# A change to a kernel

A Trainium2 kernel in raw Bass. Each change is traced through the code before it is run; then its result is given, and at the end why.

## The inputs

From the reference program:

~~~python
kernel_name = 'mk_decoder_postln_d1_seqx_r8_d5aff5'
~~~

The reference program's inputs, by name, type and shape:

~~~text
x: float32 [64, 64, 256]
ctx_2048: float32 [64, 64, 256]
mask_1xSxS2_ff0: float32 [1, 64, 64]
L0_attn_qkv: float32 [256, 768]
L0_attn_o_proj: float32 [256, 256]
L0_attn_gamma: float32 [256]
L0_attn_beta: float32 [256]
L0_xattn_Wq: float32 [256, 2048]
L0_xattn_bq: float32 [2048]
L0_xattn_Wk: float32 [256, 512]
L0_xattn_bk: float32 [512]
L0_xattn_Wv: float32 [256, 512]
L0_xattn_bv: float32 [512]
L0_xattn_Wo: float32 [2048, 256]
L0_xattn_qn_w: float32 [128]
L0_xattn_kn_w: float32 [128]
L0_ffn_gate_w: float32 [64, 256]
L0_ffn_gu_w: float32 [64, 128, 256]
L0_ffn_dp_w: float32 [64, 256, 64]
L0_ffn_sh_gate_w: float32 [64, 256]
L0_ffn_sh_up_w: float32 [64, 256]
L0_ffn_sh_down_w: float32 [256, 64]
L0_ffn_sh_gate1_w: float32 [1, 256]
~~~

## The kernel

This version passes the check below. Parts that the changes do not touch are left out, as marked.

~~~python
from collections import namedtuple
from contextlib import ExitStack
import concourse.bass as bass
from concourse import mybir
F32 = mybir.dt.float32
F32R = mybir.dt.float32r
BF16 = mybir.dt.bfloat16
I32 = mybir.dt.int32
U32 = mybir.dt.uint32
ALU = mybir.AluOpType
ACT = mybir.ActivationFunctionType
AX = mybir.AxisListType
P = 128
B, S, D = 64, 64, 256
# ... lines 15 to 20 left out
EXPERTS, INNER, TOP_K = 64, 64, 8
EPAIRS = EXPERTS // 2 + 1
GROUP = 3
GROUPS = EPAIRS // GROUP
# ... lines 25 to 36 left out
SHARED_STEPS = N // (2 * P)
SPARSE_STEPS = (N * TOP_K // P + EXPERTS) // 2
STEPS = SHARED_STEPS + SPARSE_STEPS
GU_W = EPAIRS * 512 + 256
DP_W = 2 * EPAIRS * D
# ... lines 42 to 50 left out
def decoder(nc, x, ctx, mask, qkv, o_proj, gamma, beta, wq, bq, wk, bk, wv, bv, wo, qn_w, kn_w, router, gate_up,
# ... lines 52 to 68 left out
    with ExitStack() as place:
        dp = place.enter_context(nc.sbuf_tensor("dp", [P, DP_W], F32))
# ... lines 71 to 75 left out
    attention_phase(nc, attention, x, ctx, mask, qkv, o_proj, gamma, beta, wq, bq, wk, bk, wv, bv, wo, qn_w, kn_w,
                    router, x1_d, slot_d, row_d, meta_d, place_d, first_d, bound_d, count, jump, gate_up, down, gu, dp,
# ... lines 78 to 82 left out
    expert_phase(nc, expert, combine, out, slot_d, row_d, meta_d, y_d, shared_d, place_d, first_d, bound_d, count, jump, w8, gu, dp,
# ... lines 84 to 109 left out
def attention_phase(nc, sig, x, ctx, mask, qkv, o_proj, gamma, beta, wq, bq, wk, bk, wv, bv, wo, qn_w, kn_w, router,
                    x1_d, slot_d, row_d, meta_d, place_d, first_d, bound_d, count, jump, gate_up, down, gu, dp,
                    places, rows, slot_of, weights, scattered, xrow):
    with ExitStack() as stack:
        def sb(name, shape, dt=F32):
            return stack.enter_context(nc.sbuf_tensor(name, shape, dt))
# ... lines 116 to 143 left out
        with nc.sbuf_tensor("wo_stage", [P, HEADS * D], F32) as wo_stage:
# ... lines 145 to 201 left out
        before = sb("before", [P, P], BF16)
# ... lines 203 to 221 left out
        def bank(name, n):
            return stack.enter_context(nc.psum_tensor(name, [P, n, 512], F32))
        bank_a, bank_b, bank_c, bank_d, bank_e = bank("bank_a", 2), bank("bank_b", 1), bank("bank_c", 2), \
            bank("bank_d", 2), bank("bank_e", 1)
# ... lines 226 to 265 left out
        def _(sp):
            def load_x(t):
                sp.wait_ge(sig["x_hat"], t)
                sp.dma_start(x_in[:, :], x[bass.ts(t, P), :]).then_inc(sig["x_loaded"], 16)
            def load_ctx(t):
                wait_alone(sp, sig["ctx_lo"], t, sig["sp_held"])
                sp.dma_start(ctx_in[:, :, :], ctx[:, :, bass.ts(t, P)]).then_inc(sig["ctx_loaded"], 16)
            def load_x_residual(t):
                sp.wait_ge(sig["h1_done"], t)
                sp.dma_start(x_res[:, :], x[bass.ts(t, P), :]).then_inc(sig["x_res_loaded"], 16)
            def load_x1_residual(t):
                wait_alone(sp, sig["x1_stored"], 16 * t + 16, sig["sp_held"])
                sp.wait_ge(sig["h2_done"], t)
                sp.dma_start(x1_res[:, :], x1_d[bass.ts(t, P), :]).then_inc(sig["x1_res_loaded"], 16)
            def store_x1(t):
                sp.wait_ge(sig["x1_normed"], t + 1)
                sp.dma_start(x1_d[bass.ts(t, P), :], x1[:, :]).then_inc(sig["x1_stored"], 16)
            def store_row(tile):
# ... lines 284 to 288 left out
                sp.dma_start(row_d[bass.ts(t, P), :], xrow[slot][:, :])\
                    .then_inc(sig[f"row_stored{slot}"], 16)
            def store_meta(t):
                wait_alone(sp, sig["slots_kept"], t + 1, sig["sp_held"])
                sp.wait_ge(sig["route_w"], t + 1)
                sp.dma_start(meta_d[bass.ts(t, P), :], meta[:, :]).then_inc(sig["meta_stored"], 16)
            def load_down():
# ... lines 296 to 300 left out
                own = dp[0:INNER, :].rearrange("p (g a h n) -> p g a h n", g=GROUPS, a=GROUP, h=2)
                for g in range(GROUPS):
                    for h in range(2):
                        sp.dma_start(own[:, g, :, h, :],
                                     down[g, h * INNER:(h + 1) * INNER, :].rearrange("p (a n) -> p a n", a=GROUP))\
                          .then_inc(weights["dp_in"], 16)
                sp.dma_start(dp[INNER:P, 8 * D:9 * D], down[GROUPS - 1, 0:INNER, 2 * D:3 * D])\
# ... lines 308 to 325 left out
            def clear(t):
# ... lines 327 to 330 left out
                elif pages_left:
                    rows = slot_d[bass.ds(FAR_ROW + (t - FAR_FROM) * (FAR_CHUNK * P), FAR_CHUNK * P), :]
# ... lines 333 to 387 left out
        def _(pool):
# ... lines 389 to 468 left out
            def scatter(tile, k):
# ... lines 470 to 475 left out
                nc.gpsimd.indirect_dma_start(
                    out=slot_d[:, :],
                    out_offset=bass.IndirectOffsetOnAxis(ap=xrow[slot][:, SLOT8 + k:SLOT8 + k + 1].bitcast(U32), axis=0),
# ... lines 479 to 512 left out
        def _(pe):
            def transpose_in(target, source):
                for c in range(C):
                    last = nc.tensor.transpose(target[:, c * P:(c + 1) * P], source[:, c * P:(c + 1) * P],
                                               identity[:, :])
                return last
            def product(target, left, right):
                for n, (a, b) in enumerate(PASSES):
                    for c in range(C):
                        last = nc.tensor.matmul(target, left[a][:, c, :], right(b, c), start=(n == 0 and c == 0),
                                                stop=(n == len(PASSES) - 1 and c == C - 1))
                return last
# ... lines 525 to 537 left out
            def self_score(t):
                pe.wait_ge(sig["ut_copied"], t + 1)
                for c in range(C):
                    last = nc.tensor.matmul(bank_a[:, 1, 0:P], ut[:, c, :], xn_t[:, c, :], start=(c == 0),
                                            stop=(c == C - 1))
                last.then_inc(sig["self_scored"], 1)
# ... lines 544 to 578 left out
            def query_transpose(t, n):
# ... lines 580 to 585 left out
                for h in range(half):
                    last = nc.tensor.transpose(bank_c[:, h // 4, (h % 4) * P:(h % 4 + 1) * P], q2s[:, n * half + h, :],
                                               identity[:, :])
                last.then_inc(sig["q_transposed"], 1)
            def key_transpose(t):
# ... lines 591 to 595 left out
                for g in range(KV):
                    last = nc.tensor.transpose(bank_e[:, 0, g * P:(g + 1) * P], k2s[:, g, :], identity[:, :])
                last.then_inc(sig["k_transposed"], 1)
            def cross_score(t):
                pe.wait_ge(sig["kt_copied"], t + 1)
                pe.wait_ge(sig["qt_copied"], 2 * t + 2)
                for n in range(2):
                    for p in range(PAIRS):
                        last = nc.tensor.matmul(bank_c[:, n, p * S:(p + 1) * S],
                                                q2t[:, n, 2 * p:2 * p + 2, :].rearrange("p h s -> p (h s)"),
                                                k2t[:, p // 2, n * S:(n + 1) * S], start=True, stop=True)
                    last.then_inc(sig["scored"], 1)
            def cross_probs_transpose(t):
                pe.wait_ge(sig["cross_probs"], t + 1)
                pe.wait_ge(sig["h2_done"], t)
                for p in range(PAIRS):
                    last = nc.tensor.transpose(bank_d[:, p // 4, (p % 4) * P:(p % 4 + 1) * P],
                                               s2[:, p, :, :].rearrange("p a b -> p (a b)"), identity[:, :])
                last.then_inc(sig["cross_pt"], 1)
            def cross_attend(t, m):
# ... lines 616 to 620 left out
                for g in range(2 * m, 2 * m + 2):
                    for n in range(2):
                        last = nc.tensor.matmul(bank_d[:, n, (g % 2) * 256:(g % 2 + 1) * 256],
                                                v2[n * S:(n + 1) * S, g, :], p2t[n * S:(n + 1) * S, 2 * g:2 * g + 2, :],
                                                start=True, stop=True)
                last.then_inc(sig["cross_out"], 1)
            def cross_output(t):
# ... lines 628 to 630 left out
                for n, (a, b) in enumerate(PASSES):
                    for h in range(HEADS):
                        last = nc.tensor.matmul(bank_d[:, 0, 0:D], o2t[a][:, h, :], wo_w[b][:, h, :],
                                                start=(n == 0 and h == 0),
                                                stop=(n == len(PASSES) - 1 and h == HEADS - 1))
                last.then_inc(sig["cross_proj"], 1)
# ... lines 637 to 642 left out
            def route_score(t):
                pe.wait_ge(sig["x2t_copied"], t + 1)
                for c in range(C):
                    last = nc.tensor.matmul(bank_r[:, 0:EXPERTS + 1], x2t[:, c, :], router_w[:, c, :],
                                            start=(c == 0), stop=(c == C - 1))
                last.then_inc(sig["routed"], 1)
# ... lines 649 to 681 left out
            def weight_products():
# ... lines 683 to 685 left out
                for n, home in enumerate(homes):
                    for j in range(C):
                        for c in range(C):
                            last = nc.tensor.transpose(home[:, j * D + c * P:j * D + (c + 1) * P],
                                                       parts[:, c, n * D + j * P:n * D + (j + 1) * P], identity[:, :])
                    last.then_inc(sig["w_turned"], 1)
# ... lines 692 to 694 left out
                for c in range(C):
                    for first, left, right in ((0, turned[0], turned[1]), (D, turned[2], o_w)):
                        for j in range(C):
                            last = nc.tensor.matmul(bank_c[:, c, first:first + D], left[:, j, c * P:(c + 1) * P],
                                                    right[:, j, :], start=(j == 0), stop=(j == C - 1))
                last.then_inc(sig["gh_made"], 1)
# ... lines 701 to 704 left out
        def _(act):
            def copy(done, target, source, start, count):
                act.wait_ge(sig[start], count)
                nc.scalar.activation(target, source, ACT.Copy).then_inc(sig[done], 1)
# ... lines 709 to 714 left out
            def square_queries(t, g):
                act.wait_ge(sig["q_biased"], 4 * t + g + 1)
                for h in range(4 * g, 4 * g + 4):
                    last = nc.scalar.activation(q2s[:, h, :], q2[:, h, :], ACT.Square, accum_out=q2_ss[:, h:h + 1])
                last.then_inc(sig["q_sumsq"], 1)
            def square_keys(t):
                act.wait_ge(sig["k_biased"], t + 1)
                for g in range(KV):
                    last = nc.scalar.activation(k2s[:, g, :], k2[:, g, :], ACT.Square, accum_out=k2_ss[:, g:g + 1])
                last.then_inc(sig["k_sumsq"], 1)
# ... lines 725 to 750 left out
            def copy_keys(t):
# ... lines 752 to 754 left out
                nc.scalar.activation(flat(k2t[:, :, :]), bank_e[:, 0, :], ACT.Copy, scale=key_scale[:, :])\
# ... lines 756 to 805 left out
            for n, (home, source) in enumerate(zip(turned_weights, (bank_d[:, 0, :], bank_d[:, 1, :], bank_b[:, 0, :]))):
                copy("w_copied", home, source, "w_turned", n + 1)
# ... lines 808 to 810 left out
        def _(dve):
# ... lines 812 to 1063 left out
            def table_depth():
# ... lines 1065 to 1071 left out
                nc.vector.tensor_scalar(scaled, expert, float(INNER), None, ALU.mult)\
# ... lines 1073 to 1075 left out
                nc.vector.tensor_scalar(by_pair, pair, -float(2 * INNER * GROUP - 1), None, ALU.mult)\
                    .then_inc(sig["row_found"], 1)
                nc.vector.tensor_scalar(by_group, group, float(2 * INNER * GROUP - GROUP), None, ALU.mult)\
# ... lines 1079 to 1083 left out
                nc.vector.scalar_tensor_tensor(rowi[:, :, 1], expert, float(INNER * GROUP), by_group,
                                               ALU.mult, ALU.add).then_inc(sig["depth"], 1)
            def table_rows():
# ... lines 1087 to 1091 left out
                nc.vector.scalar_tensor_tensor(place_of[:, :, 0], pair, 512.0 - 2 * INNER, scaled,
# ... lines 1093 to 1144 left out
                at(c, bias_keys)
                at(c, query_norm)
                at(c, query_square, 1)
                at(c, key_square)
                at(d, cross_out_low, 0)
            def ahead(i):
                if i == 0:
                    dve.wait_ge(sig["causal_made"], 1)
                elif i == 2:
                    dve.wait_ge(sig["small_loaded"], 16 * SMALL)
                    nc.vector.tensor_tensor(qn_c[:, :], qn_c[:, :], kn_c[:, :], ALU.mult)\
                        .then_inc(sig["key_scale_a"], 1)
                    dve.wait_ge(sig["key_scale_a"], 1)
                    nc.vector.tensor_scalar_mul(key_scale[:, :], qn_c[:, :], float(HD) ** -0.5)\
                        .then_inc(sig["key_scale"], 1)
            pipeline(dve, step, ahead=ahead, middle=mid_way)
            for make in (table_counts, table_whole, table_tiles):
                make()
            for k in range(6):
                table_scan(k)
            table_opened()
            for c in range(3):
                table_find(c)
            for make in (table_depth, table_rows, table_starts):
                make()
COMBINE_SIGNALS = """
shared_in rows_in0 rows_in1 rows_in2 rows_in3 rows_in4 weighed gathered chained stats moments var rstd normed constants4
 out_stored0 out_stored1 out_stored2 out_stored3
""".split()
EXPERT_SIGNALS = """
slots_in metas_in
identity_zeroed3 identity_made3 numbered
slots_numbered slots_open
x_in0 x_in1 x_in2 x_in3 x_in4 x_in5 x_in6 x_in7
x_turned x_copied gate_up_done silu_done gated inner_turned inner_copied y_ready y_copied
row_matched row_named row_bounded
y_stored0 y_stored1 y_stored2 y_stored3 y_scattered0 y_scattered1 y_scattered2 y_scattered3
slots_as_float w_matched w_kept w_summed
""".split()
def expert_phase(nc, sig, end, out, slot_d, row_d, meta_d, y_d, shared_d, place_d, first_d, bound_d, count, jump, w8, gu, dp,
                 places, rows, slot_of, weights, scattered, down):
    with ExitStack() as stack:
        def sb(name, shape, dt=F32):
            return stack.enter_context(nc.sbuf_tensor(name, shape, dt))
        LOADS = 5
        BY_PE = 4
        BY_DVE = TOP_K - BY_PE
        results = [sb(f"results{n}", [P, TOP_K, D]) for n in range(LOADS)]
        weighed = [sb(f"weighed{n}", [P, BY_PE, D]) for n in range(3)]
        total = [sb(f"total{n}", [P, D]) for n in range(4)]
        result = [sb(f"result{n}", [P, D]) for n in range(4)]
        sb("down_home_rest", [P, DP_W - (LOADS * TOP_K + 3 * BY_PE + 8) * D])
        shared_late = sb("shared_late", [P, TILES - 2 * KEPT, D])
        sb("gate_up_home_rest", [P, GU_W - (TILES - 2 * KEPT) * D])
        sb("tables_home", [P, 4 * TILE_ROWS + 6 * SPARSE_STEPS])
        stat = sb("stat", [P, 2, 6])
        mv = sb("mv", [P, 4, 2])
        ve = sb("ve", [P, 4])
        rs = sb("rs", [P, 4])
        minus_half = sb("minus_half4", [P, 1])
        identity = sb("identity3", [P, P])
        x_in = [sb(f"x_rows{n}", [P, 2, XW]) for n in range(8)]
        xt = [sb(f"x_turned{n}", [P, 2, C, P]) for n in range(2)]
        silu = [sb(f"silu{n}", [P, 2, INNER]) for n in range(2)]
        inter = [sb(f"inter{n}", [P, 2, INNER]) for n in range(2)]
        inter_t = [sb(f"inter_t{n}", [P, P]) for n in range(2)]
        y = [sb(f"y{n}", [P, 2, D]) for n in range(4)]
        beyond = sb("outside", [P, 2 * SPARSE_STEPS], U32)
        part = sb("part", [P, 1])
        column = sb("column", [P, TOP_K])
        match = [sb(f"match{n}", [P, 2, TOP_K]) for n in range(2)]
        matched = [sb(f"matched{n}", [P, 2]) for n in range(2)]
        named = [sb(f"named{n}", [P, 2], U32) for n in range(2)]
        target = [sb(f"target{n}", [P, 2], U32) for n in range(8)]
        slots = sb("slots", [P, TILES, TOP_K], U32)
        slots_f = slots[:, :, :].bitcast(F32)
        metas = sb("metas", [P, TILES // 2, 2 * EXPERTS])
        shared_kept = sb("shared_kept", [P, 2 * KEPT, D])
        w_match = sb("w_match", [P, TOP_K, EXPERTS])
        def bank(name, n):
# ... lines 1225 to 1231 stand in the diff
            order.append(("sparse", n))
            if n % 11 == 10 and n // 11 < later:
                order.append(("shared", SHARED_FIRST + n // 11))
        META_STEPS, META_TILES = (4, 16, 60, 88), TILES // 4
        steps_of = {step: s for s, step in enumerate(order)}
        def sparse(s):
            return order[s][0] == "sparse"
        def number(s):
            return order[s][1]
        def stays(s):
            return not sparse(s) and number(s) < KEPT
        def y_free(s):
            while s >= 0 and stays(s):
                s -= 4
            if s < 0:
                return None
            uses = sum(order[k][0] == order[s][0] and not stays(k) for k in range(s % 4, s + 1, 4))
            if sparse(s):
                return sig[f"y_scattered{s % 4}"], 32 * uses
            return sig[f"y_stored{s % 4}"], 16 * uses
        def results_loaded(t):
            return end[f"rows_in{t % LOADS}"], 16 * (t // LOADS + 1)
        def rows_loaded(s):
            return sig[f"x_in{s % 8}"], sum(48 if sparse(k) else 16 for k in range(s % 8, s + 1, 8))
        block = stack.enter_context(nc.Block())
        @block.sync
        def _(sp):
            def store_shared(s):
                k = number(s)
                sp.wait_ge(sig["y_copied"], s + 1)
                sp.dma_start(shared_d[2 * P * k:2 * P * (k + 1), :].rearrange("(j p) d -> p j d", p=P),
                             y[s % 4][:, :, :]).then_inc(sig[f"y_stored{s % 4}"], 16)
            def free_rows(s):
                if s >= 8:
                    sp.wait_ge(sig["x_turned"], s - 7)
                    if sparse(s):
                        sp.wait_ge(sig["y_ready"], s - 7)
                    if sparse(s - 8):
                        sp.wait_ge(sig["row_named"], number(s - 8) + 1)
                    else:
                        sp.wait_ge(sig["y_copied"], s - 7)
            def load_shared(s):
                k = number(s)
                free_rows(s)
                sp.dma_start(x_in[s % 8][:, :, :],
                             row_d[2 * P * k:2 * P * (k + 1), :].rearrange("(j p) d -> p j d", p=P))\
                  .then_inc(sig[f"x_in{s % 8}"], 16)
            regs = [sp.alloc_register(f"row_reg{n}") for n in range(4)]
            down_rows = down.rearrange("g p (a n) -> (g p a) n", a=GROUP)
            def load_sparse(s):
                free_rows(s)
                i = 2 * 2 * number(s)
                sp.reg_load(regs, rows[0:1, i:i + 4])
                done = sig[f"x_in{s % 8}"]
                for j in range(2):
                    at = sp.snap(regs[2 * j], min_val=1, max_val=SLOT_ROWS - P)
                    sp.dma_start(x_in[s % 8][:, j, :], slot_d[bass.ds(at, P), :]).then_inc(done, 16)
                at = sp.snap(regs[3], min_val=0, max_val=(GROUPS * P - INNER) * GROUP + GROUP - 1)
                sp.dma_start(dp[INNER:P, s % 8 * D:(s % 8 + 1) * D], down_rows[bass.ds(at, INNER, GROUP), :])\
                  .then_inc(done, 16)
            def load(s):
                if not sparse(s):
                    load_shared(s)
                    return
                if number(s) == 0:
                    sp.wait_ge(weights["tables_in"], 48)
                    for slot in range(2):
                        sp.wait_ge(scattered[slot], 16 * TOP_K * (TILES // 2))
                load_sparse(s)
            for s in range(8):
                load(s)
            for s in range(STEPS):
                if not sparse(s) and not stays(s):
                    store_shared(s)
                if s + 8 < STEPS:
                    load(s + 8)
                if s in META_STEPS:
                    t = META_STEPS.index(s) * META_TILES
                    rows_of = slice(t * P, (t + META_TILES) * P)
                    home = t % (2 * META_TILES)
                    if t >= 2 * META_TILES:
                        sp.wait_ge(sig["w_summed"], t - META_TILES)
                    sp.dma_start(metas[:, home:home + META_TILES, :], meta_d[rows_of, :].rearrange("(t p) e -> p t e", p=P))\
                      .then_inc(sig["metas_in"], 16)
                    sp.dma_start(slots[:, t:t + META_TILES, :], row_d[rows_of, SLOT8:SLOT8 + TOP_K].bitcast(U32)
                                 .rearrange("(t p) k -> p t k", p=P)).then_inc(sig["slots_in"], 16)
            for n in range(4):
                sp.wait_ge(sig[f"y_stored{n}"], 16 * sum(not sparse(s) and not stays(s) for s in range(n, STEPS, 4)))
            sp.wait_ge(sig["gate_up_done"], STEPS)
            for t in range(2 * KEPT, TILES, SHARED_LOAD):
                sp.dma_start(shared_late[:, t - 2 * KEPT:t - 2 * KEPT + SHARED_LOAD, :],
                             shared_d[t * P:(t + SHARED_LOAD) * P, :].rearrange("(t p) d -> p t d", p=P))\
                  .then_inc(end["shared_in"], 16)
            sp.wait_ge(sig["y_ready"], STEPS)
            for n in range(4):
                sp.wait_ge(sig[f"y_scattered{n}"], 32 * sum(sparse(s) for s in range(n, STEPS, 4)))
            def load_results(t):
                if t >= LOADS:
                    sp.wait_ge(end["chained"], BY_DVE * (t - LOADS + 1))
                    sp.wait_ge(end["gathered"], t - LOADS + 1)
                sp.dma_start(results[t % LOADS][:, 0:TOP_K, :].rearrange("p k d -> p (k d)"),
                             y_d[t * P * COLS:(t + 1) * P * COLS, :].rearrange("(p k) d -> p (k d)", k=COLS))\
                  .then_inc(end[f"rows_in{t % LOADS}"], 16)
            for t in range(TILES):
                load_results(t)
        @block.gpsimd
        def _(pool):
            nc.gpsimd.memset(identity[:, :], 0.0).then_inc(sig["identity_zeroed3"], 1)
            pool.wait_ge(sig["identity_zeroed3"], 1)
            nc.gpsimd.affine_select(out=identity[:, :], in_=identity[:, :], compare_op=ALU.not_equal, fill=1.0,
                                    base=0, pattern=[[-1, P]], channel_multiplier=1).then_inc(sig["identity_made3"], 1)
            nc.gpsimd.memset(minus_half[:, :], -0.5).then_inc(end["constants4"], 1)
            def fill(out, pattern, base, step):
                nc.gpsimd.iota(out, pattern, base=base, channel_multiplier=step,
                               allow_small_or_imprecise_dtypes=True).then_inc(sig["numbered"], 1)
            fill(part[:, :], [[0, 1]], 0, 1)
            fill(column[:, :], [[1, TOP_K]], 0, 0)
            def scatter(s):
# ... lines 1350 to 1356 stand in the diff
                        out_offset=bass.IndirectOffsetOnAxis(ap=target[n % 8][:, j:j + 1], axis=0),
                        in_=y[s % 4][:, j, :], in_offset=None, bounds_check=N * COLS - 1, oob_is_err=False)\
                        .then_inc(sig[f"y_scattered{s % 4}"], 16)
            for s in range(STEPS):
                if sparse(s):
                    scatter(s)
            for n in range(4):
                pool.wait_ge(sig[f"y_scattered{n}"], 32 * sum(sparse(s) for s in range(n, STEPS, 4)))
            def root(t):
                pool.wait_ge(end["var"], t + 1)
                nc.gpsimd.tensor_tensor(rs[:, t % 4:t % 4 + 1], ve[:, t % 4:t % 4 + 1], minus_half[:, :], ALU.pow)\
                    .then_inc(end["rstd"], 1)
            pool.wait_ge(end["constants4"], 1)
            for t in range(TILES):
                root(t)
        @block.tensor
        def _(pe):
            regs = [[pe.alloc_register(f"place_reg{n}_{m}") for m in range(3)] for n in range(3)]
            held = {}
            shared_at = (EPAIRS - 1) * 512, EXPERTS * D
            def load_places(s):
                i = 2 * 2 * number(s)
                own = regs[s % 3]
                pe.reg_load(own, places[0:1, i:i + 3])
                held[s] = (pe.snap(own[0], min_val=0, max_val=shared_at[0]),
                           pe.snap(own[1], min_val=0, max_val=shared_at[1]),
                           pe.snap(own[2], min_val=0, max_val=shared_at[0]))
            def turn_x(s):
                pe.wait_ge(*rows_loaded(s))
                if s >= 2:
                    pe.wait_ge(sig["x_copied"], s - 1)
                for j in range(2):
                    for c in range(C):
                        mm = nc.tensor.transpose(bank_x[:, s % 2, (2 * j + c) * P:(2 * j + c + 1) * P],
                                                 x_in[s % 8][:, j, c * P:(c + 1) * P], identity[:, :])
                mm.then_inc(sig["x_turned"], 1)
            def gate_and_up(s):
                if s == 0:
                    pe.wait_ge(weights["gu_in"], 16 * GROUPS)
                if sparse(s):
                    if number(s) == 0:
                        pe.wait_ge(weights["tables_in"], 48)
                    load_places(s)
                pe.wait_ge(sig["x_copied"], s + 1)
                if s >= 2:
                    pe.wait_ge(sig["gated"], s - 1)
                for j in range(2):
                    first = held[s][2 * j] if sparse(s) else shared_at[0]
                    for c in range(C):
                        w = gu[:, bass.ds(first + c * P, 512)].rearrange("p (w x) -> p w x", w=2)[:, :, 0:INNER]
                        mm = nc.tensor.matmul(bank_g[:, s % 2, j * P:(j + 1) * P], xt[s % 2][:, j, c, :], w,
                                              start=(c == 0), stop=(c == C - 1))
                mm.then_inc(sig["gate_up_done"], 1)
            def turn_inner(s):
# ... lines 1411 to 1429 stand in the diff
                if s < STEPS:
                    turn_x(s)
                if 0 <= s - 1 < STEPS:
                    gate_and_up(s - 1)
                if 0 <= s - 2 < STEPS:
                    turn_inner(s - 2)
                if 0 <= s - 3 < STEPS:
                    project(s - 3)
            def gather(t):
                pe.wait_ge(*results_loaded(t))
                if t >= 4:
                    pe.wait_ge(end["chained"], BY_DVE * (t - 4) + 1)
                sums = bank_s[:, t % 4, 0:D]
                if t == 2 * KEPT:
                    pe.wait_ge(end["shared_in"], 16 * (TILES - 2 * KEPT) // SHARED_LOAD)
                shared = shared_kept[:, t, :] if t < 2 * KEPT else shared_late[:, t - 2 * KEPT, :]
                nc.tensor.matmul(sums, identity[:, :], shared, start=True, stop=False)
                for n in range(BY_PE):
                    pe.wait_ge(end["weighed"], BY_PE * t + n + 1)
                    mm = nc.tensor.matmul(sums, identity[:, :], weighed[t % 3][:, n, :], start=False,
                                          stop=(n == BY_PE - 1))
                mm.then_inc(end["gathered"], 1)
            for t in range(TILES):
                gather(t)
        @block.scalar
        def _(act):
            def copy_x(s):
                act.wait_ge(sig["x_turned"], s + 1)
                if s >= 2:
                    act.wait_ge(sig["gate_up_done"], s - 1)
                nc.scalar.activation(xt[s % 2][:, :, :, :].rearrange("p j c n -> p (j c n)"), bank_x[:, s % 2, :],
                                     ACT.Copy).then_inc(sig["x_copied"], 1)
            def gate(s):
                act.wait_ge(sig["gate_up_done"], s + 1)
                if s >= 2:
                    act.wait_ge(sig["gated"], s - 1)
                nc.scalar.activation(silu[s % 2][:, :, :],
                                     bank_g[:, s % 2, 0:2 * P].rearrange("p (j x) -> p j x", j=2)[:, :, 0:INNER],
                                     ACT.Silu).then_inc(sig["silu_done"], 1)
            def copy_inner(s):
# ... lines 1470 to 1476 stand in the diff
                    copy_x(s)
                if 0 <= s - 1 < STEPS:
                    gate(s - 1)
                if 0 <= s - 2 < STEPS:
                    copy_inner(s - 2)
            def weigh(t):
                act.wait_ge(*results_loaded(t))
                if t >= 3:
                    act.wait_ge(end["gathered"], t - 2)
                for n in range(BY_PE):
                    nc.scalar.activation(weighed[t % 3][:, n, :], results[t % LOADS][:, BY_DVE + n, :], ACT.Copy,
                                         scale=w8[:, t, BY_DVE + n:BY_DVE + n + 1]).then_inc(end["weighed"], 1)
            def store(t):
                act.wait_ge(end["normed"], t + 1)
                act.dma_start(out[bass.ts(t, P), :], result[t % 4][:, :]).then_inc(end[f"out_stored{t % 4}"], 16)
            act.wait_ge(sig["w_summed"], TILES)
            for t in range(TILES + 4):
                if t < TILES:
                    weigh(t)
                if t >= 4:
                    store(t - 4)
            for n in range(4):
                act.wait_ge(end[f"out_stored{n}"], 16 * (TILES // 4))
        @block.vector
        def _(dve):
            def table_slots():
                dve.wait_ge(sig["numbered"], 2)
                dve.wait_ge(weights["tables_in"], 48)
                nc.vector.tensor_scalar(slot_of[:, 0, :], slot_of[:, 0, :], part[:, :], None, ALU.add)\
                    .then_inc(sig["slots_numbered"], 1)
                nc.vector.tensor_scalar(slot_of[:, 1, :], slot_of[:, 1, :], part[:, :], None, ALU.is_le)\
                    .then_inc(sig["slots_open"], 1)
                nc.vector.tensor_scalar(slot_of[:, 2, :], slot_of[:, 2, :], part[:, :], None, ALU.is_gt)\
                    .then_inc(sig["slots_open"], 1)
                dve.wait_ge(sig["slots_open"], 2)
                nc.vector.tensor_tensor(slot_of[:, 1, :], slot_of[:, 1, :], slot_of[:, 2, :], ALU.max)\
                    .then_inc(sig["slots_open"], 1)
                dve.wait_ge(sig["slots_open"], 3)
                nc.vector.tensor_scalar(beyond[:, :], slot_of[:, 1, :], float(1 << 20), None, ALU.mult)\
                    .then_inc(sig["slots_open"], 1)
            def match_row(s):
                n = number(s)
                dve.wait_ge(*rows_loaded(s))
                if n == 0:
                    dve.wait_ge(sig["slots_numbered"], 1)
                if n >= 2:
                    dve.wait_ge(sig["row_named"], n - 1)
                for j in range(2):
                    nc.vector.scalar_tensor_tensor(match[n % 2][:, j, :], x_in[s % 8][:, j, SLOT8:SLOT8 + TOP_K].bitcast(U32),
                                                   slot_of[:, 0, 2 * n + j:2 * n + j + 1], column[:, :], ALU.is_equal,
                                                   ALU.mult, accum_out=matched[n % 2][:, j:j + 1])\
                        .then_inc(sig["row_matched"], 1)
            def name_row(s):
                n = number(s)
                dve.wait_ge(sig["row_matched"], 2 * n + 2)
                nc.vector.tensor_tensor(named[n % 2][:, :], matched[n % 2][:, :], x_in[s % 8][:, :, TOK], ALU.add)\
                    .then_inc(sig["row_named"], 1)
            def bound_row(s):
                n = number(s)
                dve.wait_ge(sig["row_named"], n + 1)
                if n == 0:
                    dve.wait_ge(sig["slots_open"], 4)
                if n >= 8:
                    dve.wait_ge(*y_free(steps_of["sparse", n - 8]))
                nc.vector.scalar_tensor_tensor(target[n % 8][:, :], named[n % 2][:, :], 0xFFFF,
                                               beyond[:, 2 * n:2 * n + 2], ALU.bitwise_and, ALU.bitwise_or)\
                    .then_inc(sig["row_bounded"], 1)
            def gate_inner(s):
                dve.wait_ge(sig["silu_done"], s + 1)
                if s >= 2:
                    dve.wait_ge(sig["inner_turned"], s - 1)
                nc.vector.tensor_tensor(inter[s % 2][:, :, :], silu[s % 2][:, :, :],
                                        bank_g[:, s % 2, 0:2 * P].rearrange("p (j x) -> p j x", j=2)[:, :, INNER:],
                                        ALU.mult).then_inc(sig["gated"], 1)
            def copy_y(s):
                dve.wait_ge(sig["y_ready"], s + 1)
# ... lines 1553 to 1564 stand in the diff
            def find_weights(n):
                t, stage = n // 3, n % 3
                if n % (3 * META_TILES) == 0:
                    part_of = n // (3 * META_TILES)
                    dve.wait_ge(sig["metas_in"], 16 * (part_of + 1))
                    dve.wait_ge(sig["slots_in"], 16 * (part_of + 1))
                    own = slice(t, t + META_TILES)
                    nc.vector.tensor_copy(slots_f[:, own, :], slots[:, own, :]).then_inc(sig["slots_as_float"], 1)
                    dve.wait_ge(sig["slots_as_float"], part_of + 1)
                wide = [P, TOP_K, EXPERTS]
                if stage == 0:
                    nc.vector.tensor_tensor(w_match[:, :, :], metas[:, t % (2 * META_TILES), 0:EXPERTS].unsqueeze(1).to_broadcast(wide),
                                            slots_f[:, t, :].unsqueeze(2).to_broadcast(wide), ALU.is_equal)\
                        .then_inc(sig["w_matched"], 1)
                elif stage == 1:
                    dve.wait_ge(sig["w_matched"], t + 1)
                    nc.vector.tensor_tensor(w_match[:, :, :], w_match[:, :, :],
                                            metas[:, t % (2 * META_TILES), EXPERTS:].unsqueeze(1).to_broadcast(wide), ALU.mult)\
                        .then_inc(sig["w_kept"], 1)
                else:
                    dve.wait_ge(sig["w_kept"], t + 1)
                    nc.vector.tensor_reduce(w8[:, t, :], w_match[:, :, :], AX.X, ALU.add).then_inc(sig["w_summed"], 1)
            for s in range(STEPS + 3):
                now = s < STEPS and sparse(s)
                if now and number(s) == 0:
                    table_slots()
                if now:
                    match_row(s)
                if 0 <= s - 1 < STEPS:
                    gate_inner(s - 1)
                if now:
                    name_row(s)
                if 0 <= s - 3 < STEPS:
                    copy_y(s - 3)
                if now:
                    bound_row(s)
                n = number(s) - 24 if now else None
                if now and 0 <= n < 3 * TILES:
                    find_weights(n)
            def chain(t, k):
                if k == 0:
                    dve.wait_ge(end["gathered"], t + 1)
                    if t >= 4:
                        dve.wait_ge(end["normed"], t - 3)
                else:
                    dve.wait_ge(end["chained"], BY_DVE * t + k)
                nc.vector.scalar_tensor_tensor(total[t % 4][:, :], results[t % LOADS][:, k, :], w8[:, t, k:k + 1],
                                               total[t % 4][:, :] if k else bank_s[:, t % 4, 0:D], ALU.mult, ALU.add)\
                    .then_inc(end["chained"], 1)
            def stats(t):
                dve.wait_ge(end["chained"], BY_DVE * (t + 1))
                nc.vector.bn_stats(stat[:, t % 2, :], total[t % 4][:, :]).then_inc(end["stats"], 1)
            def moments(t):
                dve.wait_ge(end["stats"], t + 1)
                nc.vector.bn_aggr(mv[:, t % 4, :], stat[:, t % 2, :]).then_inc(end["moments"], 1)
            def spread(t):
                dve.wait_ge(end["moments"], t + 1)
                nc.vector.tensor_scalar_add(ve[:, t % 4:t % 4 + 1], mv[:, t % 4, 1:2], LN_EPS).then_inc(end["var"], 1)
            def norm(t):
                dve.wait_ge(end["rstd"], t + 1)
                if t >= 4:
                    dve.wait_ge(end[f"out_stored{t % 4}"], 16 * (t // 4))
                nc.vector.tensor_scalar(result[t % 4][:, :], total[t % 4][:, :], mv[:, t % 4, 0:1],
                                        rs[:, t % 4:t % 4 + 1], ALU.subtract, ALU.mult).then_inc(end["normed"], 1)
            dve.wait_ge(sig["w_summed"], TILES)
            for t in range(TILES + 2):
                for k in range(BY_DVE):
                    if t < TILES:
                        chain(t, k)
                    if 0 <= t - 1 < TILES:
                        if k == 0:
                            stats(t - 1)
                        elif k == 1:
                            moments(t - 1)
                        elif k == 2:
                            spread(t - 1)
                    if k == 2 and 0 <= t - 2 < TILES:
                        norm(t - 2)
def kernel(**inputs):
    import numpy as np
# ... lines 1645 to 1648 left out
    gu = np.zeros((2 * EPAIRS, 2, INNER, D), np.float32)
    gu[:EXPERTS] = of("L0_ffn_gu_w").reshape(EXPERTS, 2, INNER, D)
    gu[EXPERTS, 0] = of("L0_ffn_sh_gate_w")
    gu[EXPERTS, 1] = of("L0_ffn_sh_up_w")
    gu = gu.reshape(GROUPS, GROUP, 2, 2, INNER, C, P).transpose(0, 6, 1, 3, 5, 2, 4)
    dp = np.zeros((2 * EPAIRS, D, INNER), np.float32)
    dp[:EXPERTS] = of("L0_ffn_dp_w")
    dp[EXPERTS] = of("L0_ffn_sh_down_w")
    dp = dp.reshape(GROUPS, GROUP, 2, D, INNER).transpose(0, 2, 4, 1, 3)
# ... lines 1658 to 1660 left out
    arrays = {
# ... lines 1662 to 1667 left out
        "gate_up": gu.reshape(GROUPS, P, GROUP * 4 * P), "down": dp.reshape(GROUPS, P, GROUP * D),
# ... lines 1669 to 1677 left out
~~~

## The check

Each version is built for the chip and then run in the instruction-level simulator with its race detector on. The run must end, and the outputs must be finite and agree with the reference within bounds. A version can fail by a data race, a semaphore race, a deadlock, NaN or inf, wrong values, a read of memory that it has not written, or a refusal by the build. The simulator fills memory that was never written with NaN and refuses most reads of bytes that still belong to an earlier tile.

## Change 1, to the kernel above

~~~diff
--- before.py
+++ after.py
@@ -1225,7 +1225,7 @@
             return stack.enter_context(nc.psum_tensor(name, [P, n, 512], F32))
         with nc.psum_tensor("bank_s", [P, 4, 512], F32) as bank_s:
             pass
-        bank_x, bank_g, bank_i, bank_y = bank("bank_x", 2), bank("bank_g", 2), bank("bank_i", 2), bank("bank_y", 2)
+        bank_x, bank_g, bank_y = bank("bank_x", 2), bank("bank_g", 2), bank("bank_y", 4)
         later = SHARED_STEPS - SHARED_FIRST
         order = [("shared", k) for k in range(SHARED_FIRST)]
         for n in range(SPARSE_STEPS):
@@ -1350,7 +1350,8 @@
                 n = number(s)
                 pool.wait_ge(sig["y_copied"], s + 1)
                 pool.wait_ge(sig["row_bounded"], n + 1)
-                pool.wait_ge(sig["y_ready"], min(s + 2, STEPS))
+                if n % 3 == 0:
+                    pool.wait_ge(sig["y_ready"], min(s + 3, STEPS))
                 for j in range(2):
                     nc.gpsimd.indirect_dma_start(
                         out=y_d[:, :],
@@ -1411,19 +1412,20 @@
                 pe.wait_ge(sig["gated"], s + 1)
                 if s >= 2:
                     pe.wait_ge(sig["inner_copied"], s - 1)
-                nc.tensor.transpose(bank_i[:, s % 2, 0:P], inter[s % 2][:, :, :].rearrange("p j x -> p (j x)"),
+                nc.tensor.transpose(bank_g[:, s % 2, 2 * P:3 * P], inter[s % 2][:, :, :].rearrange("p j x -> p (j x)"),
                                     identity[:, :]).then_inc(sig["inner_turned"], 1)
             def project(s):
                 if s == 0:
                     pe.wait_ge(weights["dp_in"], 16 * (2 * GROUPS + 1))
                 pe.wait_ge(sig["inner_copied"], s + 1)
-                if s >= 1:
-                    pe.wait_ge(sig["y_copied"], s)
+                if s >= 2:
+                    pe.wait_ge(sig["y_copied"], s - 1)
+                home = s % 2 * 2
                 own = held[s][1] if sparse(s) else shared_at[1]
                 ring = s % 8 if sparse(s) else 8
-                nc.tensor.matmul(bank_y[:, 0, 0:D], inter_t[s % 2][0:INNER, :], dp[0:INNER, bass.ds(own, D)],
+                nc.tensor.matmul(bank_y[:, home, 0:D], inter_t[s % 2][0:INNER, :], dp[0:INNER, bass.ds(own, D)],
                                  start=True, stop=True)
-                nc.tensor.matmul(bank_y[:, 1, 0:D], inter_t[s % 2][INNER:P, :], dp[INNER:P, ring * D:(ring + 1) * D],
+                nc.tensor.matmul(bank_y[:, home + 1, 0:D], inter_t[s % 2][INNER:P, :], dp[INNER:P, ring * D:(ring + 1) * D],
                                  start=True, stop=True).then_inc(sig["y_ready"], 1)
             pe.wait_ge(sig["identity_made3"], 1)
             for s in range(STEPS + 3):
@@ -1470,7 +1472,7 @@
                 act.wait_ge(sig["inner_turned"], s + 1)
                 if s >= 2:
                     act.wait_ge(sig["y_ready"], s - 1)
-                nc.scalar.activation(inter_t[s % 2][:, :], bank_i[:, s % 2, 0:P], ACT.Copy)\
+                nc.scalar.activation(inter_t[s % 2][:, :], bank_g[:, s % 2, 2 * P:3 * P], ACT.Copy)\
                     .then_inc(sig["inner_copied"], 1)
             for s in range(STEPS + 2):
                 if s < STEPS:
@@ -1553,12 +1555,12 @@
                 if s >= 4 and not stays(s) and y_free(s - 4):
                     dve.wait_ge(*y_free(s - 4))
                 if sparse(s):
-                    nc.vector.tensor_copy(y[s % 4][:, :, :], bank_y[:, :, 0:D])\
+                    nc.vector.tensor_copy(y[s % 4][:, :, :], bank_y[:, s % 2 * 2:s % 2 * 2 + 2, 0:D])\
                         .then_inc(sig["y_copied"], 1)
                     return
                 home = shared_kept[:, 2 * number(s):2 * number(s) + 2, :] if stays(s) else y[s % 4]
                 for j in range(2):
-                    last = nc.vector.scalar_tensor_tensor(home[:, j, :], bank_y[:, j, 0:D],
+                    last = nc.vector.scalar_tensor_tensor(home[:, j, :], bank_y[:, s % 2 * 2 + j, 0:D],
                                                           x_in[s % 8][:, j, GATE:GATE + 1], x_in[s % 8][:, j, 0:D],
                                                           ALU.mult, ALU.add)
                 last.then_inc(sig["y_copied"], 1)
~~~

### Trace

1. Hunks in order.
- PSUM: `bank_i` (2 banks) disappears and `bank_y` grows from 2 to 4.
- `scatter`: the wait on `y_ready` at `min(s + 2, STEPS)` for every step becomes `min(s + 3, STEPS)` only when `n % 3 == 0`.
- `turn_inner`: the transpose target moves to `bank_g[:, s % 2, 2 * P:3 * P]`, columns 256 to 383.
- `project`: `bank_y` slots are `home = s % 2 * 2` and `home + 1`, and the wait on `y_copied` loosens from `s` to `s - 1`.
- `copy_inner`: ScalarE reads columns 256:384 of `bank_g`.
- `copy_y`: both branches read `bank_y` at `s % 2 * 2` onward.

2. PSUM space. `bank_x` 2, `bank_g` 2 and `bank_y` 4 give 8 banks of 2 KiB, exactly the per-partition total. `bank_s` is opened and closed first, so by allocation order it plausibly overlays banks 0 to 3, now `bank_x` and `bank_g`; before, the same. `bank_g` uses 384 of 512 fp32 columns per bank. The transpose output is fp32, as are its input and identity, and each stays inside one bank. The build has no visible objection.

3. `bank_y` double use. Step 0 writes slots 0,1; step 1 slots 2,3; step 2 slots 0,1 after `pe.wait_ge(sig["y_copied"], s - 1)`, that is 1, so `copy_y(0)` has read. Step 50 waits for 49, so `copy_y(48)` is done. The last step has the same parity rule. DVE reads `s % 2 * 2:s % 2 * 2 + 2`, the pair written by `project(s)`, after `y_ready` reaches s+1. While PE writes pair s%2, DVE may read the other pair: different banks. The shared branch reads `s % 2 * 2 + j`, consistent. This closes on the `s - 1` count.

4. `inter_t` and the ring under the looser `project`. `copy_inner(s)` rewrites `inter_t[s % 2]` after `y_ready` at s-1, which covers `project(s-2)`. `dp[INNER:P]` slot s%8 is reloaded only after `sp.wait_ge(sig["y_ready"], s - 7)` for the new s, so `project(s-8)` is complete. `y[s % 4]` is rewritten only after `y_free(s - 4)`. None of these depended on the stricter count.

5. Does the changed wait in `scatter` matter for data? It reads `y[s % 4]` and `target[n % 8]`; `y_copied` s+1 and `row_bounded` n+1 remain and cover both writers. The old `y_ready` wait protects no operand of this DMA, so skipping it on two of three sparse steps loses no order among printed lines.

6. Could the longer wait deadlock? `scatter(s)` waits for `project(s+2)`. That project needs `y_copied` s+1 (`copy_y(s)`) and, earlier on PE's queue in the same trip, `turn_inner(s+3)`, which needs `gate_inner(s+3)`. DVE reaches that at trip s+4, after `copy_y(s)` at trip s+3 and before `copy_y(s+1)`. `copy_y(s+1)` needs at most the scatter of s-3, already issued. `bound_row` at trip s+3 or s+4 waits on the scatter eight sparse steps back. `copy_y(s+4)`, which does need `scatter(s)`, comes at trip s+7. No cycle. At the end `min(..., STEPS)` is reached by `project(STEPS-1)`.

7. The merged bank. Write side of the transpose: `turn_inner(s)` waits `gated` s+1, and `gate_inner(s)` waits `silu_done` s+1, so both reads of bank s%2 for step s are done. It also waits `inner_copied` s-1, so `copy_inner(s-2)` has finished. Closed for the transpose itself.

8. Is the next writer of that same bank ordered after `copy_inner(s)`? The writer is `gate_and_up(s+2)`, into columns 0:256. Its per-step waits are `x_copied` s+3 and `gated` s+1. Neither names `inner_copied`.
PE queue: trip s+2 ends `turn_inner(s)`, `project(s-1)`; trip s+3 runs `turn_x(s+3)`, `gate_and_up(s+2)`, `turn_inner(s+1)`, `project(s)`. `project(s)` has the wait on `inner_copied` s+1, but stands after `gate_and_up(s+2)`. `project(s-1)` only asks for `inner_copied` s.
ScalarE queue: trip s+2 is `copy_x(s+2)`, `gate(s+1)`, `copy_inner(s)`. Thus `x_copied` s+3 comes before `copy_inner(s)` and proves nothing about it.

9. Numbers for s=0. `turn_inner(0)` writes bank slot 0, columns 256:384. `copy_inner(0)` may start on `inner_turned` 1. PE goes on: `turn_x(3)` needs `x_copied` 2; `gate_and_up(2)` needs, beside `tables_in` 48, `x_copied` 3 and `gated` 1, all possible with `inner_copied` still 0. It writes slot 0, columns 0:256, while ScalarE may be reading slot 0, columns 256:384. For s=50: `gate_and_up(52)` asks 53 and 51, and again misses `copy_inner(50)`. The final such pair is s=STEPS-3 against `gate_and_up(STEPS-1)`.

10. Do disjoint columns excuse this? The bytes differ and the start flag clears only written-bits, so the values survive on that ground. However, the Trainium skill's PSUM page says a TensorE write and a ScalarE read in one bank and quadrant at once raise a collision even at disjoint columns, and that guarding must be by bank and quadrant. Both accesses span all 128 partitions. Before the change `bank_i` had banks of its own, so the missing wait was harmless.

11. How likely is a real overlap? Between `turn_inner(s)` and `gate_and_up(s+2)` PE runs two 256-column matmuls and four transposes, against a 128-column copy on ScalarE, so the copy often ends first. This is spacing in time, not an order; a detector that needs concurrent timing or overlapping bytes could miss it.

12. Hand-over to `gather`. If `bank_s` overlays `bank_g`, the last `copy_inner` is covered by `project(STEPS-1)` waiting `inner_copied` STEPS ahead of `gather(0)`.

13. Weighing. Double-buffered `bank_y`, the scatter wait and the space all hold. The one fault is the unordered PE write against the ScalarE read in one `bank_g` bank, present from the first steps. The forecast is a PSUM bank conflict, with real doubt because the columns are disjoint and the usual timing keeps the two apart.

Verdict before the run: it fails with a data race (chance of passing: 36 in 100).

### Result

The version failed with a data race.

~~~text
PsumBankConflict: PSUM bank conflict (core 0): Activation READ(bank_g) and the earlier PE WRITE(bank_g) both use PSUM bank 2, partitions 0-31, and nothing orders them: the earlier instruction is PE instruction #5104 and engine Activation is only synchronized with PE instructions through #5097.
Prior Instruction I-10991 :  PE Matmult out=[dt.float32@bank_g_set+128:[[1024, 128], [1, 128]]] in=[dt.float32@gu_set:R[PE_tmp_10989][[17152, 128], [256, 2], [1, 64]], dt.float32@x_turned0_set+256:[[512, 128], [1, 128]]] start_tensor_calc=True stop_tensor_calc=False tile_size=(128, 128) tile_position=(0, 0) 
Current Instruction I-19592 : ACT Activation wait:S[inner_turned]>=1 out=[dt.float32@inter_t0_set:[[128, 128], [1, 128]]] in=[dt.float32@bank_g_set+256:[[1024, 128], [1, 128]], 0, 1, 0] func=ActivationFunctionType.Copy  update:S[inner_copied]++1
~~~

## Trying a fix

Step 8 found this fault. The ACT instruction reading `bank_g` from column 256 on `inner_turned` 1 is `copy_inner(0)`; the PE write #5104 at column 128 fits the third matmul of `gate_and_up(2)`, seven after the transpose, #5097. A repair that keeps the transposed tile in `bank_g` must order `copy_inner(s)` before `gate_and_up(s+2)`, so the wait belongs there.

~~~diff
--- before.py
+++ after.py
@@ -1402,4 +1402,5 @@
                 if s >= 2:
                     pe.wait_ge(sig["gated"], s - 1)
+                    pe.wait_ge(sig["inner_copied"], s - 1)
                 for j in range(2):
                     first = held[s][2 * j] if sparse(s) else shared_at[0]
~~~

`gate_and_up(s)` now starts after `copy_inner(s-2)`, the last reader of its bank. That copy needs `turn_inner(s-2)` and `project(s-4)`, both earlier on PE, and on ScalarE `gate(s-1)`, which needs only `gate_and_up(s-1)`; so no cycle appears. DVE reads of the bank stay ordered through `gated` and `silu_done`. No PSUM is added. The remaining risk is a second fault in the `bank_y` pairs or the thinned `scatter` wait, where the counts look sound. Chance of passing: 88 in 100.

The patched version passed the check.

The run confirms that ordering `copy_inner(s-2)` before `gate_and_up(s)` clears the conflict; no chip ran the patched version. The patch cures the fault and keeps the whole change, giving up the overlap of those two. The forecast's "which needs only `gate_and_up(s-1)`" is false: from step 3 on, `gate(s-1)` also waits for `gated` s-2. That comes from `gate_inner(s-3)`, so still no cycle.

## Why change 1 failed

The deciding rule is the PSUM page's in the Trainium skill: a TensorE write and a ScalarE read of one bank and quadrant need ordering even at disjoint columns. Before the change `bank_i` held the transposed tile in banks of its own, and its next writer, `turn_inner(s+2)`, waited for `inner_copied` s+1.

On a chip (not run) an overlap in time raises `PSUM_COLLISION`, and by that page the read mostly returns wrong data.

The trace in hindsight. Steps 8 to 10 decided it: they name the pair, the waits that miss it and the bank rule.

Step 11 is false in its count for the reported pair. "PE runs two 256-column matmuls and four transposes" does not hold at s=0, where `project(-1)` does not exist and only four transposes stand between. Its "the copy often ends first" and step 13's "usual timing keeps the two apart" are guesses: the message lists the matmul as the earlier instruction and the read as the current one.

The doubt whether disjoint columns escape the detector is settled; they do not. The patched version keeps the double-buffered `bank_y` and the `n % 3` scatter wait and passes, which supports steps 3 to 6. Step 2's overlay of `bank_s` was a guess; the message's bank 2 for `bank_g` agrees with it.

To carry over. When a PSUM tile moves into spare columns of a bank that another PE product also writes, check that every PE write to a quadrant of that bank is ordered, directly or through other waits, against every ScalarE or VectorE access to that quadrant, since disjoint columns of one bank and quadrant still collide.
